# A change to a kernel

A Trainium2 kernel in raw Bass. Each change is traced through the code before it is run; then its result is given, and at the end why.

## The inputs

From the reference program:

~~~python
kernel_name = 'mk_dlrm_tower_d1_rec_r8_fd3d3f'
~~~

The reference program's inputs, by name, type and shape:

~~~text
dense_ctx: float32 [2048, 16]
ids: int32 [2048, 32]
tbl_0: float32 [1000, 64]
tbl_1: float32 [1000, 64]
tbl_2: float32 [1250, 64]
tbl_3: float32 [12500, 64]
tbl_4: float32 [1250, 64]
tbl_5: float32 [125000, 64]
tbl_6: float32 [125000, 64]
tbl_7: float32 [12500, 64]
tbl_8: float32 [12500, 64]
tbl_9: float32 [1250, 64]
tbl_10: float32 [1000, 64]
tbl_11: float32 [1250, 64]
tbl_12: float32 [1250, 64]
tbl_13: float32 [1250, 64]
tbl_14: float32 [12500, 64]
tbl_15: float32 [125000, 64]
tbl_16: float32 [1250, 64]
tbl_17: float32 [1250, 64]
tbl_18: float32 [1250, 64]
tbl_19: float32 [1000, 64]
tbl_20: float32 [1000, 64]
tbl_21: float32 [12500, 64]
tbl_22: float32 [12500, 64]
tbl_23: float32 [1000, 64]
tbl_24: float32 [12500, 64]
tbl_25: float32 [1000, 64]
tbl_26: float32 [1250, 64]
tbl_27: float32 [1250, 64]
tbl_28: float32 [1250, 64]
tbl_29: float32 [1250, 64]
tbl_30: float32 [1250, 64]
tbl_31: float32 [1250, 64]
W_top1: float32 [512, 512]
b_top1: float32 [512]
W_top2: float32 [512, 256]
b_top2: float32 [256]
W_top3: float32 [256, 1]
L0_rec_kernel: float32 [64, 496, 64]
~~~

## The kernel

This version passes the check below.

~~~python
from contextlib import ExitStack
import concourse.bass as bass
from concourse import mybir
F32 = mybir.dt.float32
F32R = mybir.dt.float32r
I32 = mybir.dt.int32
ALU = mybir.AluOpType
ACT = mybir.ActivationFunctionType
P = 128
BATCH, FIELDS, E = 2048, 32, 64
PAIRS = FIELDS * (FIELDS - 1) // 2
DENSE, H1, H2 = 16, 512, 256
CHUNK = 512
CHUNKS = BATCH // CHUNK
SUBS = CHUNK // P
GROUPS = FIELDS // 2
ROW_SLOTS = 8
TWICE_SLOTS = 2
SPLIT_SLOTS = 4
PROD_SLOTS = 4
RAW_UNDER = 8
STAGE_SLOTS = GROUPS - 1 - RAW_UNDER
AHEAD = 5
DOUBLED_AHEAD = 2
EARLY_FIELDS = 10
DELAY = 2
FIRST_STAGES = [8, 10, 14, 18, 22, 26]
KT = H1 // P
OT = H1 // P
HT = H2 // P
SEL_ROWS = 32
LAST_ROWS = SEL_ROWS - DENSE // 4
def plan_units():
    units = []
    for g in range(1, GROUPS):
        if g % 2:
            units.append(("diag", g // 2))
        units += [("full", a, g) for a in range(g)]
    return units
UNITS = plan_units()
NU = len(UNITS)
UNIT_COLS = [3 * E if u[0] == "diag" else 4 * E for u in UNITS]
COL_OF = [sum(UNIT_COLS[:n]) for n in range(NU)]
KW_COLS = sum(UNIT_COLS)
STAGE_RATE = [0, 3, 3, 2, 1.3, .8, .4, .4]
STAGE_COLS = 8 * E
STAGES = -(-KW_COLS // STAGE_COLS)
UNIT_AT = {u: n for n, u in enumerate(UNITS)}
GROUP_OF = [2 * u[1] + 1 if u[0] == "diag" else u[2] for u in UNITS]
def sum_plan():
    return [(n, x) for n, u in enumerate(UNITS) for x in range(1 if u[0] == "diag" else 2)]
SUMS = sum_plan()
PER_TILE = 4 * SEL_ROWS // 2
def pairs_of(n, x):
    u = UNITS[n]
    if u[0] == "diag":
        return [(4 * u[1], 4 * u[1] + 1), (4 * u[1] + 2, 4 * u[1] + 3)]
    return [(2 * u[1], 2 * u[2] + x), (2 * u[1] + 1, 2 * u[2] + x)]
def last_unit_of(f):
    if f % FIELDS == 0:
        return -1
    return UNIT_AT[("diag", f // 4)] if f % 4 == 1 else UNIT_AT[("full", f // 2 - 1, f // 2)]
def plan_events():
    after = {}
    for f in range(AHEAD, FIELDS + AHEAD):
        free = last_unit_of(f - SPLIT_SLOTS)
        g = f // 2 - 1
        if f < EARLY_FIELDS:
            at = free
        elif f < FIELDS:
            at = UNIT_AT[("full", 0, g)] + (1 if f % 2 == 0 else g // 2)
        elif f < FIELDS + 2:
            at = UNIT_AT[("full", 0, GROUPS - 1)] + (3 if f % 2 == 0 else 7)
        else:
            at = NU - 1
        after.setdefault(at, []).append(f)
    events = []
    for n in range(NU):
        events += [("unit", n)] + [("prep", f) for f in after.get(n, [])]
    return events
EVENTS = plan_events()
def plan_vector_events():
    events = [e for e in EVENTS if e[0] == "unit"]
    for f in reversed(range(AHEAD, FIELDS + AHEAD)):
        at = [e for e in EVENTS[:EVENTS.index(("prep", f))] if e[0] == "unit"][-1][1]
        if f < FIELDS:
            at = max(at, min(at + DELAY, GROUP_OF.index(f // 2) - 2))
        elif f < FIELDS + 2:
            at += DELAY
        events.insert(events.index(("unit", at)) + 1, ("prep", f))
    return events
VECTOR_EVENTS = plan_vector_events()
def plan_sums_at():
    at, issued = [], 0
    for kind, n in EVENTS:
        ready = sum(s[0] <= n - 2 for s in SUMS) if kind == "unit" else 0
        todo = []
        while ready - issued >= 4:
            todo += range(issued, issued + 4)
            issued += 4
        if kind == "unit" and issued < sum(s[0] <= n - PROD_SLOTS + 1 for s in SUMS):
            todo += range(issued, ready)
            issued = ready
        at.append(todo)
    return at, list(range(issued, len(SUMS)))
SUMS_AT, SUMS_LEFT = plan_sums_at()
def stages_of(n):
    return -(-(COL_OF[n] + UNIT_COLS[n]) // STAGE_COLS)
def stage_target(n):
    last = [e for e in EVENTS[:EVENTS.index(("prep", 2 * RAW_UNDER))] if e[0] == "unit"][-1][1]
    at = [FIRST_STAGES[-1]]
    for m in range(last + 1):
        at.append(at[-1] + STAGE_RATE[min(GROUP_OF[m],len(STAGE_RATE)-1)])
    return min(STAGES, int(at[n + 1] if n < last else STAGES))
Z_LOADS = 5
MLP_LOADS = 2 + 4 + (CHUNKS - 1) * Z_LOADS
def tower_kernel(nc, ids, dense_t, k_units, w1, b1, w2, b2, w3, tables, y_out):
    ctx = ExitStack()
    with ctx:
        def sb(name, shape, dt=F32):
            return ctx.enter_context(nc.sbuf_tensor(name, shape, dt))
        def ps(name, shape):
            return ctx.enter_context(nc.psum_tensor(name, shape, F32))
        def sem(name):
            return ctx.enter_context(nc.semaphore(name))
        kw_at = -(-nc.sbuf_base // 32) * 32
        kw = sb("kw", [P, KW_COLS], F32R)
        x_pair_at = -(-nc.sbuf_base // 32) * 32
        x_pair = sb("x_pair", [P, GROUPS - 1, CHUNK])
        z_out = sb("z_out", [P, CHUNK])
        x_diag = sb("x_diag", [P, CHUNK])
        x_high = sb("x_high", [P, SPLIT_SLOTS, CHUNK], F32R)
        x_low = sb("x_low", [P, SPLIT_SLOTS, CHUNK], F32R)
        prod = sb("prod", [P, PROD_SLOTS, 2, CHUNK])
        rows = sb("rows", [P, ROW_SLOTS, SUBS, E])
        rows_twice = sb("rows_twice", [P, TWICE_SLOTS, SUBS, 2, E])
        idx = sb("idx", [P, 2, FIELDS // 2 * SUBS], I32)
        ident = sb("ident", [P, P])
        sel = sb("sel", [P, 2 * SEL_ROWS])
        b1_sb = sb("b1_sb", [P, OT])
        b2_sb = sb("b2_sb", [P, HT])
        w3_sb = sb("w3_sb", [P, HT])
        k_raw = nc.alloc_sbuf_tensor_at("k_raw", [P, STAGE_SLOTS, STAGE_COLS], F32,
                                        offset=x_pair_at + RAW_UNDER * CHUNK * 4)
        taken = [kw_at]
        def over_kw(name, shape):
            t = nc.alloc_sbuf_tensor_at(name, shape, F32, offset=taken[0])
            n = 4
            for d in shape[1:]:
                n *= d
            taken[0] += n
            return t
        z_in = over_kw("z_in", [P, CHUNKS, KT, CHUNK])
        w1_sb = over_kw("w1_sb", [P, KT, H1])
        w2_sb = over_kw("w2_sb", [P, OT, H2])
        units_under_loads = sum(4 * col < taken[0] - kw_at for col in COL_OF)
        h1_sb = over_kw("h1_sb", [P, OT, CHUNK])
        h2_sb = over_kw("h2_sb", [P, HT, CHUNK])
        y_sb = over_kw("y_sb", [1, BATCH])
        assert taken[0] - kw_at <= KW_COLS * 4
        z_dram = nc.dram_tensor("z_scratch", [CHUNKS, KT, P, CHUNK], F32, kind="Internal").ap()
        t_ps = [ps(f"t_ps{i}", [P, 2, CHUNK]) for i in range(2)]
        z_ps = [ps(f"z_ps{i}", [P, CHUNK]) for i in range(2)]
        xt_ps = [ps(f"xt_ps{i}", [P, CHUNK]) for i in range(2)]
        idx_landed = [sem(f"idx_landed{i}") for i in range(2)]
        rows_landed = [sem(f"rows_landed{i}") for i in range(ROW_SLOTS)]
        k_landed = [sem(f"k_landed{i}") for i in range(STAGE_SLOTS)]
        small_landed = sem("small_landed")
        zeros_set = sem("zeros_set")
        ident_set = sem("ident_set")
        sel_zeros_set = sem("sel_zeros_set")
        sel_set = sem("sel_set")
        field_turn = sem("field_turn")
        rows_doubled = sem("rows_doubled")
        xt_ready = sem("xt_ready")
        x_copied = sem("x_copied")
        x_ready = sem("x_ready")
        k_high = sem("k_high")
        k_ready = sem("k_ready")
        t_ready = sem("t_ready")
        prod_ready = sem("prod_ready")
        prod_used = sem("prod_used")
        z_copied = sem("z_copied")
        z_stored = sem("z_stored")
        mlp_landed = sem("mlp_landed")
        z_last_landed = sem("z_last_landed")
        h1_summed = sem("h1_summed")
        h1_ready = sem("h1_ready")
        h2_summed = sem("h2_summed")
        h2_ready = sem("h2_ready")
        y_summed = sem("y_summed")
        y_ready = sem("y_ready")
        y_stored = sem("y_stored")
        block = ctx.enter_context(nc.Block())
        @block.sync
        def _(sp):
            def load_idx(c, half):
                sp.dma_start(idx[:, half, :], ids[c, half]).then_inc(idx_landed[half], 16)
            for half in range(2):
                load_idx(0, half)
            for s in range(STAGES):
                slot = s % STAGE_SLOTS
                if s >= STAGE_SLOTS:
                    sp.wait_ge(k_ready, s - STAGE_SLOTS + 1)
                lo, hi = s * STAGE_COLS, min((s + 1) * STAGE_COLS, KW_COLS)
                for half in range(2):
                    sp.dma_start(k_raw[64 * half:64 * half + 64, slot, 0:hi - lo], k_units[:, lo:hi]).then_inc(k_landed[slot], 16)
                if s == 4:
                    sp.dma_start(b1_sb[:, :], b1).then_inc(small_landed, 16)
                    sp.dma_start(b2_sb[:, :], b2).then_inc(small_landed, 16)
                    sp.dma_start(w3_sb[:, :], w3).then_inc(small_landed, 16)
            def store_z(c, k):
                sp.wait_ge(z_copied, c * KT + k + 1)
                sp.dma_start(z_dram[c, k], z_out[:, :]).then_inc(z_stored, 16)
            def next_idx(c, half):
                sp.wait_ge(rows_doubled, c * FIELDS + (half + 1) * (FIELDS // 2))
                load_idx(c + 1, half)
            def load_z(c, landed):
                sp.dma_start(z_in[:, c, 0:KT - 1, :], z_dram[c, 0:KT - 1].rearrange("k p b -> p k b")
                             ).then_inc(landed, 16)
                for q in range(4):
                    own = slice(SEL_ROWS * q, SEL_ROWS * q + LAST_ROWS)
                    sp.dma_start(z_in[own, c, KT - 1, :], z_dram[c, KT - 1, own, :]).then_inc(landed, 16)
            with sp.Fori(0, CHUNKS - 1) as c:
                store_z(c, 0)
                next_idx(c, 0)
                store_z(c, 1)
                store_z(c, 2)
                next_idx(c, 1)
                store_z(c, 3)
            store_z(CHUNKS - 1, 0)
            next_idx(CHUNKS - 1, 0)
            store_z(CHUNKS - 1, 1)
            sp.wait_ge(t_ready, (CHUNKS - 1) * NU + units_under_loads)
            sp.wait_ge(z_stored, (CHUNKS - 1) * KT * 16)
            sp.dma_start(w1_sb[:, :, :], w1).then_inc(mlp_landed, 16)
            sp.dma_start(w2_sb[:, :, :], w2).then_inc(mlp_landed, 16)
            for q in range(4):
                sp.dma_start(z_in[SEL_ROWS * q + LAST_ROWS:SEL_ROWS * (q + 1), :, KT - 1, :],
                             dense_t[q * (DENSE // 4):(q + 1) * (DENSE // 4), :].rearrange("d (c b) -> d c b", c=CHUNKS)
                             ).then_inc(mlp_landed, 16)
            for c in range(CHUNKS - 1):
                load_z(c, mlp_landed)
            store_z(CHUNKS - 1, 2)
            store_z(CHUNKS - 1, 3)
            sp.wait_ge(z_stored, CHUNKS * KT * 16)
            load_z(CHUNKS - 1, z_last_landed)
            sp.wait_ge(y_ready, CHUNKS)
            sp.dma_start(y_out, y_sb[:, :]).then_inc(y_stored, 16)
            sp.wait_ge(y_stored, 16)
        @block.gpsimd
        def _(pool):
            nc.gpsimd.memset(ident[:, :], 0.0).then_inc(zeros_set, 1)
            pool.wait_ge(zeros_set, 1)
            nc.gpsimd.affine_select(out=ident[:, :], in_=ident[:, :], compare_op=ALU.not_equal, fill=1.0,
                                    base=0, pattern=[[-1, P]], channel_multiplier=1).then_inc(ident_set, 1)
            def gather(c, f, first):
                half, at = f // (FIELDS // 2), f % (FIELDS // 2)
                if at == 0:
                    pool.wait_ge(idx_landed[half], c * 16 + 16)
                if not first or f >= ROW_SLOTS:
                    pool.wait_ge(rows_doubled, c * FIELDS + f - ROW_SLOTS + 1)
                pool.sem_inc(field_turn, 1)
                for t in range(SUBS):
                    nc.gpsimd.indirect_dma_start(
                        out=rows[:, f % ROW_SLOTS, t, :], out_offset=None, in_=tables[f],
                        in_offset=bass.IndirectOffsetOnAxis(ap=idx[:, half, at * SUBS + t:at * SUBS + t + 1], axis=0),
                    ).then_inc(rows_landed[f % ROW_SLOTS], 16)
            for f in range(FIELDS):
                gather(0, f, True)
            with pool.Fori(1, CHUNKS) as c:
                for f in range(FIELDS):
                    gather(c, f, False)
            for f in range(AHEAD + DOUBLED_AHEAD):
                gather(CHUNKS, f, False)
        @block.scalar
        def _(act):
            def double_rows(c, f):
                gathers = (c * (FIELDS // ROW_SLOTS) + f // ROW_SLOTS + 1) * SUBS
                act.wait_ge(rows_landed[f % ROW_SLOTS], gathers * 16)
                nc.scalar.activation(rows_twice[:, f % TWICE_SLOTS, :, :, :],
                                     rows[:, f % ROW_SLOTS, :, None, :].to_broadcast([P, SUBS, 2, E]),
                                     ACT.Copy).then_inc(rows_doubled, 1)
            def split_high(s):
                act.wait_ge(k_landed[s % STAGE_SLOTS], 32 * (s // STAGE_SLOTS + 1))
                lo, hi = s * STAGE_COLS, min((s + 1) * STAGE_COLS, KW_COLS)
                nc.scalar.activation(kw[:, lo:hi], k_raw[:, s % STAGE_SLOTS, 0:hi - lo], ACT.Copy).then_inc(k_high, 1)
            def copy_field(c, f, first):
                act.wait_ge(xt_ready, c * FIELDS + f + 1)
                xt, g = xt_ps[f % 2], f % FIELDS // 2
                if f % 4 == 2:
                    if f >= AHEAD:
                        act.wait_ge(prod_ready, c * NU + UNIT_AT[("diag", f // 4 - 1)] + 1)
                    act.wait_ge(x_copied, c * FIELDS + f - 1)
                    nc.scalar.activation(x_diag[0:64, :], x_pair[0:64, g - 1, :], ACT.Copy)
                    nc.scalar.activation(x_diag[64:128, :], xt[64:128, :], ACT.Copy)
                side = slice(64, 128) if f % 2 else slice(0, 64)
                if first and f == 2 * RAW_UNDER:
                    act.wait_ge(k_ready, STAGES)
                if f >= FIELDS:
                    act.wait_ge(prod_ready, c * NU + UNIT_AT[("full", g, GROUPS - 1)] + 1)
                if f % FIELDS == 0:
                    nc.scalar.activation(x_pair[side, g, :], xt[side, :], ACT.Copy).then_inc(x_copied, 1)
                    return
                if g < GROUPS - 1:
                    nc.scalar.activation(x_pair[side, g, :], xt[side, :], ACT.Copy)
                if f >= AHEAD and (f - SPLIT_SLOTS) % FIELDS:
                    act.wait_ge(t_ready, c * NU + last_unit_of(f - SPLIT_SLOTS) + 1)
                nc.scalar.activation(x_high[:, f % SPLIT_SLOTS, :], xt[:, :], ACT.Copy).then_inc(x_copied, 1)
            def copy_z(c, k, first):
                last_sum = min((k + 1) * PER_TILE, len(SUMS)) - 1
                act.wait_ge(prod_used, c * NU + SUMS[last_sum][0] + 1)
                if not first or k >= 1:
                    act.wait_ge(z_stored, (c * KT + k) * 16)
                nc.scalar.activation(z_out[:, :], z_ps[k % 2][:, :], ACT.Copy).then_inc(z_copied, 1)
            def chunk(c, first):
                staged, issued, copied = FIRST_STAGES[-1], 0, 0
                for todo, (kind, n) in zip(SUMS_AT, EVENTS):
                    if kind == "unit":
                        while first and staged < stage_target(n):
                            split_high(staged)
                            staged += 1
                    else:
                        copy_field(c, n, first)
                        double_rows(c, n + DOUBLED_AHEAD)
                    if copied < (issued - 1) // PER_TILE:
                        copy_z(c, copied, first)
                        copied += 1
                    issued += len(todo)
                for k in range(copied, KT):
                    copy_z(c, k, first)
            def split_first(f):
                for s in range(FIRST_STAGES[f - 1] if f else 0, FIRST_STAGES[f]):
                    split_high(s)
            split_first(0)
            for f in range(DOUBLED_AHEAD):
                double_rows(0, f)
            for f in range(AHEAD):
                copy_field(0, f, True)
                split_first(f + 1)
                double_rows(0, f + DOUBLED_AHEAD)
            chunk(0, True)
            with act.Fori(1, CHUNKS) as c:
                chunk(c, False)
            def relu_1(n, first):
                for o in range(OT):
                    act.wait_ge(h1_summed, n * OT + o + 1)
                    if not first and o == 0:
                        act.wait_ge(h2_summed, n * HT)
                    nc.scalar.activation(h1_sb[:, o, :], t_ps[o // 2][:, o % 2, :], ACT.Relu,
                                         bias=b1_sb[:, o:o + 1]).then_inc(h1_ready, 1)
            def relu_2(n, first):
                for o in range(HT):
                    act.wait_ge(h2_summed, n * HT + o + 1)
                    if not first and o == 0:
                        act.wait_ge(y_summed, n)
                    nc.scalar.activation(h2_sb[:, o, :], z_ps[o][:, :], ACT.Relu,
                                         bias=b2_sb[:, o:o + 1]).then_inc(h2_ready, 1)
            act.wait_ge(small_landed, 48)
            relu_1(0, True)
            relu_2(0, True)
            with act.Fori(1, CHUNKS - 1) as n:
                relu_1(n, False)
                relu_2(n, False)
            relu_1(CHUNKS - 1, False)
            relu_2(CHUNKS - 1, False)
        @block.vector
        def _(dve):
            def split_low(s):
                lo, hi = s * STAGE_COLS, min((s + 1) * STAGE_COLS, KW_COLS)
                dve.wait_ge(k_high, s + 1)
                nc.vector.tensor_tensor(kw[64:128, lo:hi], k_raw[64:128, s % STAGE_SLOTS, 0:hi - lo],
                                        kw[64:128, lo:hi].bitcast(F32), ALU.subtract).then_inc(k_ready, 1)
            def low_part(c, f):
                dve.wait_ge(x_copied, c * FIELDS + f + 1)
                if f % FIELDS == 0:
                    dve.sem_inc(x_ready, 1)
                    return
                slot = f % SPLIT_SLOTS
                nc.vector.tensor_tensor(x_low[:, slot, :], xt_ps[f % 2][:, :], x_high[:, slot, :].bitcast(F32),
                                        ALU.subtract).then_inc(x_ready, 1)
            def multiply(c, n, first):
                dve.wait_ge(t_ready, c * NU + n + 1)
                if not first or n >= PROD_SLOTS:
                    dve.wait_ge(prod_used, c * NU + n - PROD_SLOTS + 1)
                if UNITS[n][0] == "diag":
                    nc.vector.tensor_tensor(prod[:, n % PROD_SLOTS, 0, :], t_ps[n % 2][:, 0, :], x_diag[:, :],
                                            ALU.mult).then_inc(prod_ready, 1)
                else:
                    x_i = x_pair[:, UNITS[n][1]:UNITS[n][1] + 1, :].to_broadcast([P, 2, CHUNK])
                    nc.vector.tensor_tensor(prod[:, n % PROD_SLOTS, :, :], t_ps[n % 2][:, :, :], x_i,
                                            ALU.mult).then_inc(prod_ready, 1)
            def chunk(c, first):
                staged = FIRST_STAGES[-1]
                for kind, n in VECTOR_EVENTS:
                    if kind == "unit":
                        while first and staged < stage_target(n):
                            split_low(staged)
                            staged += 1
                        multiply(c, n, first)
                    else:
                        low_part(c, n)
            nc.vector.memset(sel[:, :], 0.0).then_inc(sel_zeros_set, 1)
            dve.wait_ge(sel_zeros_set, 1)
            nc.vector.memset(sel[0:64, SEL_ROWS - 2:SEL_ROWS - 1], 1.0).then_inc(sel_set, 1)
            nc.vector.memset(sel[64:128, SEL_ROWS - 1:SEL_ROWS], 1.0).then_inc(sel_set, 1)
            for f in range(AHEAD):
                for s in range(FIRST_STAGES[f - 1] if f else 0, FIRST_STAGES[f]):
                    split_low(s)
                low_part(0, f)
            for s in range(FIRST_STAGES[AHEAD - 1], FIRST_STAGES[AHEAD]):
                split_low(s)
            chunk(0, True)
            with dve.Fori(1, CHUNKS) as c:
                chunk(c, False)
            with dve.Fori(0, CHUNKS) as n:
                dve.wait_ge(y_summed, n + 1)
                nc.vector.tensor_copy(y_sb[0:1, bass.ds(n * CHUNK, CHUNK)], xt_ps[0][0:1, :]).then_inc(y_ready, 1)
        @block.tensor
        def _(pe):
            def transpose(c, f, first):
                pe.wait_ge(rows_doubled, c * FIELDS + f + 1)
                if not first or f >= 2:
                    pe.wait_ge(x_ready, c * FIELDS + f - 1)
                for t in range(SUBS):
                    last = nc.tensor.transpose(xt_ps[f % 2][:, t * P:(t + 1) * P],
                                               rows_twice[:, f % TWICE_SLOTS, t, :, :].rearrange("p a e -> p (a e)"),
                                               ident[:, :])
                last.then_inc(xt_ready, 1)
            def contract(c, n, first):
                u = UNITS[n]
                if not first or n >= 2:
                    pe.wait_ge(prod_ready, c * NU + n - 1)
                if n == 0 or GROUP_OF[n] != GROUP_OF[n - 1]:
                    pe.wait_ge(x_ready, c * FIELDS + 2 * GROUP_OF[n] + 2)
                if first:
                    pe.wait_ge(k_ready, stages_of(n))
                for x in range(2):
                    diag = u[0] == "diag"
                    at = COL_OF[n] + (E if diag else P) * x
                    k_part = kw[:, at:at + P]
                    out = t_ps[n % 2][:, 0 if diag else x, :]
                    slot = (4 * u[1] + 1 + 2 * x if diag else 2 * u[2] + x) % SPLIT_SLOTS
                    nc.tensor.matmul(out, k_part, x_high[:, slot, :], start=not (diag and x), stop=False)
                    last = nc.tensor.matmul(out, k_part, x_low[:, slot, :], start=False, stop=not (diag and not x))
                last.then_inc(t_ready, 1)
            def sum_over_e(c, m, first):
                n, x = SUMS[m]
                k, q, r = m // PER_TILE, m % 4, m % PER_TILE // 4
                if m % PER_TILE == 0 and not (first and k < 2):
                    pe.wait_ge(z_copied, c * KT + k - 1)
                if x == 0:
                    pe.wait_ge(prod_ready, c * NU + n + 1)
                mm = nc.tensor.matmul(z_ps[k % 2][SEL_ROWS * q:SEL_ROWS * (q + 1), :],
                                      sel[:, SEL_ROWS - 2 - 2 * r:2 * SEL_ROWS - 2 - 2 * r], prod[:, n % PROD_SLOTS, x, :],
                                      start=r == 0, stop=m + 4 >= len(SUMS) or r == PER_TILE // 4 - 1)
                if m == len(SUMS) - 1 or SUMS[m + 1][0] != n:
                    mm.then_inc(prod_used, 1)
            def chunk(c, first):
                for todo, (kind, n) in zip(SUMS_AT, EVENTS):
                    if kind == "unit":
                        contract(c, n, first)
                    else:
                        transpose(c, n, first)
                    for m in todo:
                        sum_over_e(c, m, first)
                for m in SUMS_LEFT:
                    sum_over_e(c, m, first)
            pe.wait_ge(ident_set, 1)
            pe.wait_ge(sel_set, 2)
            for f in range(AHEAD):
                transpose(0, f, True)
            chunk(0, True)
            with pe.Fori(1, CHUNKS) as c:
                chunk(c, False)
            def layer_1(n, first):
                for o in range(OT):
                    if not first:
                        pe.wait_ge(h1_ready, (n - 1) * OT + o + 1)
                    for k in range(KT):
                        last = nc.tensor.matmul(t_ps[o // 2][:, o % 2, :], w1_sb[:, k, o * P:(o + 1) * P],
                                                z_in[:, n, k, :], start=k == 0, stop=k == KT - 1)
                    last.then_inc(h1_summed, 1)
            def layer_2(n, first):
                pe.wait_ge(h1_ready, (n + 1) * OT)
                for o in range(HT):
                    if not first:
                        pe.wait_ge(h2_ready, (n - 1) * HT + o + 1)
                    for k in range(OT):
                        last = nc.tensor.matmul(z_ps[o][:, :], w2_sb[:, k, o * P:(o + 1) * P], h1_sb[:, k, :],
                                                start=k == 0, stop=k == OT - 1)
                    last.then_inc(h2_summed, 1)
            def layer_3(n, first):
                pe.wait_ge(h2_ready, (n + 1) * HT)
                if not first:
                    pe.wait_ge(y_ready, n)
                for k in range(HT):
                    last = nc.tensor.matmul(xt_ps[0][0:1, :], w3_sb[:, k:k + 1], h2_sb[:, k, :],
                                            start=k == 0, stop=k == HT - 1)
                last.then_inc(y_summed, 1)
            pe.wait_ge(mlp_landed, 16 * MLP_LOADS)
            pe.wait_ge(z_copied, CHUNKS * KT)
            pe.wait_ge(x_ready, CHUNKS * FIELDS + AHEAD)
            pe.wait_ge(small_landed, 48)
            layer_1(0, True)
            layer_1(1, False)
            layer_2(0, True)
            layer_3(0, True)
            with pe.Fori(2, CHUNKS - 1) as n:
                layer_1(n, False)
                layer_2(n - 1, False)
                layer_3(n - 1, False)
            pe.wait_ge(z_last_landed, 16 * Z_LOADS)
            layer_1(CHUNKS - 1, False)
            for n in range(CHUNKS - 2, CHUNKS):
                layer_2(n, False)
                layer_3(n, False)
def kernel(**inputs):
    import numpy as np
    import concourse.bacc as bacc
    from concourse.bass_utils import run_bass_kernel_spmd
    ids = np.asarray(inputs["ids"])
    by_chunk = ids.reshape(CHUNKS, SUBS, P, 2, FIELDS // 2).transpose(0, 3, 2, 4, 1)
    by_chunk = by_chunk.reshape(CHUNKS, 2, P, FIELDS // 2 * SUBS)
    by_chunk = np.concatenate([by_chunk, by_chunk[:1]], axis=0)
    pair_at = {}
    for n, (i, j) in enumerate(zip(*np.triu_indices(FIELDS, k=1))):
        pair_at[int(i), int(j)] = n
    k = np.asarray(inputs["L0_rec_kernel"])
    parts, zeros = [], np.zeros((E, E), k.dtype)
    for n, u in enumerate(UNITS):
        if u[0] == "diag":
            first, second = (k[:, pair_at[pair]] for pair in pairs_of(n, 0))
            parts += [first, zeros, second]
        else:
            parts += [k[:, pair_at[pair]] for x in range(2) for pair in pairs_of(n, x)]
    w1 = np.asarray(inputs["W_top1"])
    order = np.zeros((KT, 4, SEL_ROWS), np.int64)
    for m, (n, x) in enumerate(SUMS):
        for y, pair in enumerate(pairs_of(n, x)):
            order[m // PER_TILE, m % 4, 2 * (m % PER_TILE // 4) + y] = pair_at[pair]
    order[KT - 1, :, LAST_ROWS:] = PAIRS + np.arange(DENSE).reshape(4, DENSE // 4)
    def tiles(a, n):
        return np.ascontiguousarray(a.reshape(n, P, -1).transpose(1, 0, 2))
    arrays = {
        "ids": by_chunk,
        "dense_t": np.asarray(inputs["dense_ctx"]).T,
        "k_units": np.concatenate(parts, axis=1),
        "w1": tiles(w1[order.reshape(-1)], KT),
        "b1": np.asarray(inputs["b_top1"]).reshape(OT, P).T,
        "w2": tiles(np.asarray(inputs["W_top2"]), OT),
        "b2": np.asarray(inputs["b_top2"]).reshape(HT, P).T,
        "w3": np.asarray(inputs["W_top3"]).reshape(HT, P).T,
    }
    arrays |= {f"tbl_{f}": np.asarray(inputs[f"tbl_{f}"]) for f in range(FIELDS)}
    arrays = {name: np.ascontiguousarray(a) for name, a in arrays.items()}
    nc = bacc.Bacc("TRN2", target_bir_lowering=False, num_devices=1)
    ap = {name: nc.dram_tensor(f"{name}_dram", a.shape, mybir.dt.from_np(a.dtype), kind="ExternalInput").ap()
          for name, a in arrays.items()}
    y = nc.dram_tensor("y_dram", (1, BATCH), F32, kind="ExternalOutput").ap()
    tower_kernel(nc, ap["ids"], ap["dense_t"], ap["k_units"], ap["w1"], ap["b1"], ap["w2"], ap["b2"], ap["w3"],
                 [ap[f"tbl_{f}"] for f in range(FIELDS)], y)
    r = run_bass_kernel_spmd(nc, [{f"{name}_dram": a for name, a in arrays.items()}], core_ids=[0])
    return r.results[0]["y_dram"].reshape(BATCH, 1)
~~~

## The check

Each version is built for the chip and then run in the instruction-level simulator with its race detector on. The run must end, and the outputs must be finite and agree with the reference within bounds. A version can fail by a data race, a semaphore race, a deadlock, NaN or inf, wrong values, a read of memory that it has not written, or a refusal by the build. The simulator fills memory that was never written with NaN and refuses most reads of bytes that still belong to an earlier tile. The race detector takes semaphore waits and drains, with what follows from them, as order. Queue order serves between TensorE's matmuls and transposes, except in the row-tile case below; on another engine it does not order a compute instruction's write after an earlier compute instruction's read, whatever the distance. It also counts as data races, when nothing orders them, two engines on one PSUM bank and 32-partition quadrant, reads included; two matmuls from different row tiles of one tiling mode into one bank and quadrant; and two Pool instructions in which different Q7 cores both read or both write the same 16 partitions, the cores being counted from each operand's start partition. A wait on an engine's compute instruction covers its earlier compute instructions. Most reads of SBUF or PSUM bytes last written under another tensor's name are refused, padding included.

## Change 1, to the kernel above

~~~diff
--- before.py
+++ after.py
@@ -16,15 +16,16 @@
 GROUPS = FIELDS // 2
 ROW_SLOTS = 8
 TWICE_SLOTS = 2
-SPLIT_SLOTS = 4
+SPLIT_SLOTS = 5
 PROD_SLOTS = 4
 RAW_UNDER = 8
 STAGE_SLOTS = GROUPS - 1 - RAW_UNDER
-AHEAD = 5
+AHEAD = 6
 DOUBLED_AHEAD = 2
 EARLY_FIELDS = 10
+NEXT_AT = [3, 5, 8, 10, 12, 14]
 DELAY = 2
-FIRST_STAGES = [8, 10, 14, 18, 22, 26]
+FIRST_STAGES = [8, 10, 14, 18, 22, 24, 26]
 KT = H1 // P
 OT = H1 // P
 HT = H2 // P
@@ -56,23 +57,29 @@
     if u[0] == "diag":
         return [(4 * u[1], 4 * u[1] + 1), (4 * u[1] + 2, 4 * u[1] + 3)]
     return [(2 * u[1], 2 * u[2] + x), (2 * u[1] + 1, 2 * u[2] + x)]
+def plan_slots():
+    slots = [None, 1, 2, 4]
+    for g in range(2, GROUPS):
+        slots += {3: (1, 2), 4: (4, 0), 5: (3, 1), 6: (2, 4)}.get(g, (1, 2) if g % 2 == 0 and g > 2 else (0, 3))
+    return slots
+SLOT_OF = plan_slots()
 def last_unit_of(f):
-    if f % FIELDS == 0:
-        return -1
     return UNIT_AT[("diag", f // 4)] if f % 4 == 1 else UNIT_AT[("full", f // 2 - 1, f // 2)]
+def slot_free_after(f):
+    for before in range(f - 1, max(0, f - FIELDS), -1):
+        if SLOT_OF[before % FIELDS] == SLOT_OF[f % FIELDS]:
+            return last_unit_of(before) if before < FIELDS else None
+    return None
 def plan_events():
-    after = {}
+    after, at = {}, 0
     for f in range(AHEAD, FIELDS + AHEAD):
-        free = last_unit_of(f - SPLIT_SLOTS)
         g = f // 2 - 1
         if f < EARLY_FIELDS:
-            at = free
+            at = max(at, slot_free_after(f))
         elif f < FIELDS:
             at = UNIT_AT[("full", 0, g)] + (1 if f % 2 == 0 else g // 2)
-        elif f < FIELDS + 2:
-            at = UNIT_AT[("full", 0, GROUPS - 1)] + (3 if f % 2 == 0 else 7)
         else:
-            at = NU - 1
+            at = UNIT_AT[("full", 0, GROUPS - 1)] + NEXT_AT[f - FIELDS]
         after.setdefault(at, []).append(f)
     events = []
     for n in range(NU):
@@ -85,7 +92,7 @@
         at = [e for e in EVENTS[:EVENTS.index(("prep", f))] if e[0] == "unit"][-1][1]
         if f < FIELDS:
             at = max(at, min(at + DELAY, GROUP_OF.index(f // 2) - 2))
-        elif f < FIELDS + 2:
+        elif f < FIELDS + 4:
             at += DELAY
         events.insert(events.index(("unit", at)) + 1, ("prep", f))
     return events
@@ -128,7 +135,6 @@
         x_pair_at = -(-nc.sbuf_base // 32) * 32
         x_pair = sb("x_pair", [P, GROUPS - 1, CHUNK])
         z_out = sb("z_out", [P, CHUNK])
-        x_diag = sb("x_diag", [P, CHUNK])
         x_high = sb("x_high", [P, SPLIT_SLOTS, CHUNK], F32R)
         x_low = sb("x_low", [P, SPLIT_SLOTS, CHUNK], F32R)
         prod = sb("prod", [P, PROD_SLOTS, 2, CHUNK])
@@ -288,12 +294,6 @@
             def copy_field(c, f, first):
                 act.wait_ge(xt_ready, c * FIELDS + f + 1)
                 xt, g = xt_ps[f % 2], f % FIELDS // 2
-                if f % 4 == 2:
-                    if f >= AHEAD:
-                        act.wait_ge(prod_ready, c * NU + UNIT_AT[("diag", f // 4 - 1)] + 1)
-                    act.wait_ge(x_copied, c * FIELDS + f - 1)
-                    nc.scalar.activation(x_diag[0:64, :], x_pair[0:64, g - 1, :], ACT.Copy)
-                    nc.scalar.activation(x_diag[64:128, :], xt[64:128, :], ACT.Copy)
                 side = slice(64, 128) if f % 2 else slice(0, 64)
                 if first and f == 2 * RAW_UNDER:
                     act.wait_ge(k_ready, STAGES)
@@ -304,9 +304,9 @@
                     return
                 if g < GROUPS - 1:
                     nc.scalar.activation(x_pair[side, g, :], xt[side, :], ACT.Copy)
-                if f >= AHEAD and (f - SPLIT_SLOTS) % FIELDS:
-                    act.wait_ge(t_ready, c * NU + last_unit_of(f - SPLIT_SLOTS) + 1)
-                nc.scalar.activation(x_high[:, f % SPLIT_SLOTS, :], xt[:, :], ACT.Copy).then_inc(x_copied, 1)
+                if f >= AHEAD and slot_free_after(f) is not None:
+                    act.wait_ge(t_ready, c * NU + slot_free_after(f) + 1)
+                nc.scalar.activation(x_high[:, SLOT_OF[f % FIELDS], :], xt[:, :], ACT.Copy).then_inc(x_copied, 1)
             def copy_z(c, k, first):
                 last_sum = min((k + 1) * PER_TILE, len(SUMS)) - 1
                 act.wait_ge(prod_used, c * NU + SUMS[last_sum][0] + 1)
@@ -376,7 +376,7 @@
                 if f % FIELDS == 0:
                     dve.sem_inc(x_ready, 1)
                     return
-                slot = f % SPLIT_SLOTS
+                slot = SLOT_OF[f % FIELDS]
                 nc.vector.tensor_tensor(x_low[:, slot, :], xt_ps[f % 2][:, :], x_high[:, slot, :].bitcast(F32),
                                         ALU.subtract).then_inc(x_ready, 1)
             def multiply(c, n, first):
@@ -384,8 +384,12 @@
                 if not first or n >= PROD_SLOTS:
                     dve.wait_ge(prod_used, c * NU + n - PROD_SLOTS + 1)
                 if UNITS[n][0] == "diag":
-                    nc.vector.tensor_tensor(prod[:, n % PROD_SLOTS, 0, :], t_ps[n % 2][:, 0, :], x_diag[:, :],
-                                            ALU.mult).then_inc(prod_ready, 1)
+                    h = UNITS[n][1]
+                    x_odd = x_pair[64:128, 2 * h + 1, :] if 2 * h + 1 < GROUPS - 1 else xt_ps[1][64:128, :]
+                    nc.vector.tensor_tensor(prod[0:64, n % PROD_SLOTS, 0, :], t_ps[n % 2][0:64, 0, :],
+                                            x_pair[0:64, 2 * h, :], ALU.mult)
+                    nc.vector.tensor_tensor(prod[64:128, n % PROD_SLOTS, 0, :], t_ps[n % 2][64:128, 0, :],
+                                            x_odd, ALU.mult).then_inc(prod_ready, 1)
                 else:
                     x_i = x_pair[:, UNITS[n][1]:UNITS[n][1] + 1, :].to_broadcast([P, 2, CHUNK])
                     nc.vector.tensor_tensor(prod[:, n % PROD_SLOTS, :, :], t_ps[n % 2][:, :, :], x_i,
@@ -440,7 +444,7 @@
                     at = COL_OF[n] + (E if diag else P) * x
                     k_part = kw[:, at:at + P]
                     out = t_ps[n % 2][:, 0 if diag else x, :]
-                    slot = (4 * u[1] + 1 + 2 * x if diag else 2 * u[2] + x) % SPLIT_SLOTS
+                    slot = SLOT_OF[4 * u[1] + 1 + x if diag else 2 * u[2] + x]
                     nc.tensor.matmul(out, k_part, x_high[:, slot, :], start=not (diag and x), stop=False)
                     last = nc.tensor.matmul(out, k_part, x_low[:, slot, :], start=False, stop=not (diag and not x))
                 last.then_inc(t_ready, 1)
@@ -531,7 +535,7 @@
     for n, u in enumerate(UNITS):
         if u[0] == "diag":
             first, second = (k[:, pair_at[pair]] for pair in pairs_of(n, 0))
-            parts += [first, zeros, second]
+            parts += [first, zeros, second.T]
         else:
             parts += [k[:, pair_at[pair]] for x in range(2) for pair in pairs_of(n, x)]
     w1 = np.asarray(inputs["W_top1"])
~~~

### Trace

1. Hunks, in diff order:
   - Constants: SPLIT_SLOTS 5, AHEAD 6, new NEXT_AT, and FIRST_STAGES with seven entries.
   - Planning: `SLOT_OF` and `slot_free_after` are added. `plan_events` takes early positions from slot reuse and next-chunk positions from NEXT_AT. The Vector list delays next-chunk fields below FIELDS + 4.
   - Memory: `x_diag` goes, and x_high and x_low get a fifth slot.
   - `copy_field`: the x_diag copies and their waits on prod_ready and x_copied go. The x_high slot and its t_ready wait change.
   - `low_part` takes the new slot. `multiply` splits a diag unit into two half-partition instructions, reading x_pair or `xt_ps[1]`.
   - `contract` reads the slots of 4h+1 and 4h+2. The host transposes the second diag block.

2. Space. Two arrays grow by one slot of 512 × 4 = 2048 bytes each (4096 in all), and x_diag gives back 2048. Net growth is 2 KiB per partition. No new allocation is needed elsewhere, because the k_raw overlay is anchored at x_pair, which did not move. FIRST_STAGES has entries for f = 0..6, so `split_first(f + 1)` with f = 5 reads index 6, which exists. Its last value is still 26.

3. Diag arithmetic. The old lower half was K^T x_{4h+3}, times x_{4h+2}. The new one is the transposed block applied to x_{4h+2}, times x_{4h+3}. Both equal x_j^T K x_i. The upper half uses x_{4h+1} and x_{4h}, held in `x_pair[0:64, 2 * h, :]`. The lower half reads `x_pair[64:128, 2 * h + 1, :]`, which is field 4h+3. The values agree.

4. Are those x_pair halves written before the read? The diag unit is first of group 2h+1, and contract waits `x_ready >= c*32 + 2*(2h+1) + 2`, so fields through 4h+3 are through low_part. That follows x_copied, which follows the x_pair copy on ScalarE. The multiply waits on t_ready, so the read is ordered.

5. Slots by hand. SLOT_OF[0..3] = None, 1, 2, 4. For g = 2 the default with `g > 2` false gives (0, 3), so f4 = 0 and f5 = 3. Then f6, f7 = 1, 2; f8, f9 = 4, 0; f10, f11 = 3, 1; f12, f13 = 2, 4; f14, f15 = 0, 3; f16, f17 = 1, 2. A middle case is f15: slot 3 was held by f10, last used by full(4,5) = unit 17, and the copy waits t_ready 18. That write is closed by its wait.

6. Units: 0 diag0, 1 full(0,1), 2 full(0,2), 3 full(1,2), 4 diag1, 5 to 7 group 3, 8 to 11 group 4. Early positions in `plan_events`:
   - f6: slot 1 was held by f1, last unit 0, so at = 0.
   - f7: slot 2 was held by f2, full(0,1), so at = 1.
   - f8: slot 4 was held by f3, full(0,1), so at = max(1, 1) = 1.
   - f9: slot 0 was held by f4, full(1,2), so at = 3.

   The TensorE order is contract 0, transpose 6, contract 1, transpose 7, transpose 8, contract 2, contract 3, transpose 9.

7. Vector positions come from `at = max(at, min(at + DELAY, GROUP_OF.index(f // 2) - 2))`. For f6, GROUP_OF.index(3) = 4, so min(2, 2) = 2 and at = 2. For f7, min(3, 2) = 2. For f8, at = 1, index(4) = 8, so min(3, 6) = 3. The Vector order is multiply 0, 1, 2, low_part 6, low_part 7, multiply 3, low_part 8.

8. Does transpose 8 get its x_ready? It waits `x_ready, c * FIELDS + f - 1`, which is 7 for c = 0. The prologue runs low_part for f = 0..5, so x_ready = 6. The seventh increment belongs to low_part 6, after multiply 2. Multiply 2 starts with `dve.wait_ge(t_ready, c * NU + n + 1)`, which is t_ready >= 3. The third t_ready increment is contract 2's, and contract 2 stands behind transpose 8 on TensorE. The cycle is transpose 8 → low_part 6 → multiply 2 → contract 2 → transpose 8.

9. Can another increment break it? x_ready is raised only in low_part, and t_ready only at the end of contract. ScalarE can finish copy_field 6, since it needs t_ready >= 1, and copy_field 7 with t_ready >= 2, but it raises neither semaphore. Multiplies 0 and 1 complete and the queue then stands at multiply 2. Both queues are in order for these waits, so timing cannot help.

10. The old plan for comparison, with AHEAD 5: f5 at 0, f6 and f7 at 1, f8 at 3. Transpose 7 needed low_part 5, placed on VectorE at max(0, min(2, 0)) = 0. Transpose 8, after contract 3, needed low_part 6, placed after multiply 2, whose contract had already issued. The old order has no such cycle; moving f8 from 3 to 1 closes it.

11. Remaining places. Let F0 be full(0,15), so NU - 1 = F0 + 14. Fields 32 to 37 go after F0+3, 5, 8, 10, 12, 14. Copy 36 waits t_ready NU, while VectorE meets low_part 36 after multiply F0+12. Contract F0+14 needs only multiply F0+12, so the end of a chunk does not lock. Transpose 33 overwrites xt_ps[1] after contract F0+5, which waited for multiply F0+3, past diag 7's read at F0-1; that read is ordered.

12. For h = 7, `x_odd` is `xt_ps[1][64:128, :]` while the other input is t_ps: two PSUM tensor inputs in one VectorE instruction. The Trainium skill's PSUM page allows at most one and says the second is read as zeros with no error reported. This is a second fault, giving wrong values on the chip. Whether the builder refuses it is not shown. In a run it lies at diag 7, far behind unit 2.

13. Weighing. The cycle of step 8 holds on every schedule, in the first chunk, after two units. The PSUM operand fault would come first only through a build refusal, which nothing printed states. The forecast is a hang with TensorE on x_ready 7 and VectorE on t_ready 3.

Verdict before the run: it deadlocks (chance of passing: 2 in 100).

### Result

The version was refused by the build.

~~~text
AssertionError: tensor_tensor: in0 and in1 cannot both be in PSUM; an instruction reads at most one non-scalar input from PSUM (copy one to SBUF first)
  line 367, in tower_kernel: @block.vector
  line 417, in _: chunk(0, True)
  line 404, in chunk: multiply(c, n, first)
  line 391, in multiply: nc.vector.tensor_tensor(prod[64:128, n % PROD_SLOTS, 0, :], t_ps[n % 2][64:128, 0, :],
~~~

## Trying a fix

Step 12 found the refused operands: line 391 multiplies `t_ps` by `xt_ps[1][64:128, :]` when `h` is 7. The repair can stage field 31 in SBUF; unit 112's unused prod half costs no space. Step 8's cycle remains, so with transpose 8 kept ahead of contract 2, `low_part` 6 must precede multiply 2.

~~~diff
--- before.py
+++ after.py
@@ -92,5 +92,6 @@
         at = [e for e in EVENTS[:EVENTS.index(("prep", f))] if e[0] == "unit"][-1][1]
         if f < FIELDS:
-            at = max(at, min(at + DELAY, GROUP_OF.index(f // 2) - 2))
+            turn = [e for e in EVENTS[:EVENTS.index(("prep", f + 2))] if e[0] == "unit"][-1][1]
+            at = max(at, min(at + DELAY, GROUP_OF.index(f // 2) - 2, turn))
         elif f < FIELDS + 4:
             at += DELAY
@@ -198,4 +199,5 @@
         y_ready = sem("y_ready")
         y_stored = sem("y_stored")
+        x_last_copied = sem("x_last_copied")
         block = ctx.enter_context(nc.Block())
         @block.sync
@@ -386,5 +388,10 @@
                 if UNITS[n][0] == "diag":
                     h = UNITS[n][1]
-                    x_odd = x_pair[64:128, 2 * h + 1, :] if 2 * h + 1 < GROUPS - 1 else xt_ps[1][64:128, :]
+                    if 2 * h + 1 < GROUPS - 1:
+                        x_odd = x_pair[64:128, 2 * h + 1, :]
+                    else:
+                        x_odd = prod[64:128, n % PROD_SLOTS, 1, :]
+                        nc.vector.tensor_copy(x_odd, xt_ps[1][64:128, :]).then_inc(x_last_copied, 1)
+                        dve.wait_ge(x_last_copied, c + 1)
                     nc.vector.tensor_tensor(prod[0:64, n % PROD_SLOTS, 0, :], t_ps[n % 2][0:64, 0, :],
                                             x_pair[0:64, 2 * h, :], ALU.mult)
~~~

The copy follows the wait for unit 108's sums, and its own semaphore orders the multiply after it. Unit 112's sum never reads that prod half; unit 116 reuses it only after prod_used. The new cap puts `low_part` 6 after multiply 1, so transpose 8 can run, and leaves the other fields in place. No SBUF is added. The remaining risk is an unseen race in the new schedule, which weighs less than these orderings. Chance of passing: 88 in 100.

The patched version passed the check.

The pass confirms that the three hunks together build, end and give right values; the patched version was not run on a chip. The operand fault is cured: both `tensor_tensor` halves now take one PSUM input. No run tested the `turn` cap alone, so that hunk is not proven by itself. Given up are one unit of field 6's delay and, per chunk, one extra VectorE copy with a wait for it.

## Why change 1 failed

At most one non-scalar input of a VectorE instruction may come from PSUM; the message states it, and the Trainium skill's PSUM page gives the same limit. The condition selects PSUM only at h = 7, because `x_pair` has no slot 15. Before the change the lower-half operand was field 30's, which ScalarE had copied from `xt_ps[0]` into `x_diag` in SBUF.

The second fault is an order that two in-order queues cannot satisfy: a `low_part` that a transpose waits for must not stand behind a multiply whose contract follows that transpose.

On a chip. The build refuses this version, so no program exists and nothing reaches a chip.

The trace in hindsight. Step 13 is where the forecast went wrong. Step 12 had found the exact operand pair, but step 13 put the hang first on the ground that a build refusal is something "nothing printed states". The place of diag 7 "far behind unit 2" orders events in a run only. The build issues every instruction before there is a run, and the check names "a refusal by the build", with the PSUM page's one-input limit at hand.

The cycle of step 8 recounts correctly, but the hang itself was never run. Steps 9 and 13 name the wrong place for VectorE to stop. Before multiply 2 it issues `split_low(32)`, since `stage_target` is 32 for unit 1 and 35 for unit 2, and that waits for `k_high` to reach 33. ScalarE has raised it only to 32: its `copy_field` 8 stands before its splits for unit 2 and waits for transpose 8. By the code VectorE would stop there, ahead of the wait for t_ready 3, and TensorE would still stop at x_ready 7. The patched version does not have the cycle: `turn` is 1 for field 6, so its `low_part` follows multiply 1. Steps 5 to 7 and the comparison in step 10 hold.

To carry over. When a change makes a VectorE instruction's operand depend on a condition, evaluate the odd branch and count the tensor inputs from PSUM. Rank an operand that breaks a limit the builder checks, as it does the one-PSUM-input limit here, ahead of a deadlock between waits, since the build comes before anything runs.
